# A change to a kernel

A Trainium2 kernel in raw Bass. Each change is traced through the code before it is run; then its result is given, and at the end why.

## The inputs

From the reference program:

~~~python
kernel_name = 'mk_conv_seq_d2_conv_nhwc768_r4_295d19'
~~~

The reference program's inputs, by name, type and shape:

~~~text
x: float32 [1, 48, 48, 192]
L0_conv_qkv_w: float32 [192, 576]
L0_conv_qkv_b: float32 [576]
L0_conv_proj_w: float32 [192, 192]
L0_conv_proj_b: float32 [192]
L0_conv_rel_pos_h: float32 [95, 16]
L0_conv_rel_pos_w: float32 [95, 16]
L0_conv_ln1_g: float32 [192]
L0_conv_ln1_b: float32 [192]
L0_conv_ln2_g: float32 [192]
L0_conv_ln2_b: float32 [192]
L0_conv_mlp_w1: float32 [192, 768]
L0_conv_mlp_b1: float32 [768]
L0_conv_mlp_w2: float32 [768, 192]
L0_conv_mlp_b2: float32 [192]
L1_conv_g1: float32 [192]
L1_conv_be1: float32 [192]
L1_conv_g2: float32 [192]
L1_conv_be2: float32 [192]
L1_conv_w1: float32 [8, 24, 24, 2]
L1_conv_b1: float32 [8, 24, 2]
L1_conv_w2: float32 [8, 24, 24, 2]
L1_conv_b2: float32 [8, 24, 2]
L1_conv_fc1_w: float32 [192, 768]
L1_conv_fc1_b: float32 [768]
L1_conv_fc2_w: float32 [768, 192]
L1_conv_fc2_b: float32 [192]
~~~

## The kernel

This version passes the check below. Parts that the changes do not touch are left out, as marked.

~~~python
from contextlib import ExitStack
import concourse.bass as bass
from concourse import mybir
F32 = mybir.dt.float32
F16 = mybir.dt.float16
ALU = mybir.AluOpType
ACT = mybir.ActivationFunctionType
AX = mybir.AxisListType.X
ds = bass.ds
S = 48
N = S * S
C = 192
C2 = C // 2
NH = 12
HD = C // NH
SCALE = HD ** -0.5
T = 96
NT = N // T
CT = 4
NC = NT // CT
CW = CT * T
HID = 4 * C
HM = HID // 128
KT = N // 128
QW = 2 * CW
NQ = N // QW
STEPS = NQ * KT
GS = STEPS // NQ
MP = 5
MW = 464
GT = KT // NQ
GU = GT * MP
LEAD = 15
H3 = 3
OR = 6
OT = S // OR
KF = S // 2 + 1
NB = 8
BS = C // NB
R3 = S // 3
NV = 9
QR = 3 * HD + 4 * R3
LAM = 0.01
KG = 5
G = KF // KG
EPS = 1e-5
WS = 256.0
def chunks(eng, body):
    body(0, True)
    body(1, True)
    with eng.Fori(2, NC - 1) as c:
        body(c, True)
    body(NC - 1, False)
def wait_used(eng, sem, count):
    if not (isinstance(count, int) and count <= 0):
        eng.wait_ge(sem, count)
def norm_chunk(dve, nc, src, stats, mv, rstd, dst, sem, n, dst_free, beside_root=lambda: None):
    dve.nop(nofuse=True)
    for t in range(CT):
# ... lines 60 to 66 left out
    dve.wait_ge(sem["mean"], n + 1)
    nc.vector.tensor_scalar(rstd[:, 0, :], mv[:, :, 1], EPS, None, ALU.add).then_inc(sem["var"], 1)
    beside_root()
    dve.wait_ge(sem["rstd"], n + 1)
    dst_free()
    for t in range(CT):
        ins = nc.vector.tensor_scalar(dst[:, t, :], src[:, t, :], mv[:, t, 0:1], rstd[:, 1, t:t + 1],
                                      ALU.subtract, ALU.mult)
    ins.then_inc(sem["out"], 1)
def norm_root(pool, nc, rstd, sem, n):
    pool.wait_ge(sem["var"], n + 1)
    nc.gpsimd.tensor_tensor(rstd[:, 1, :], rstd[:, 0, :], rstd[:, 2, :], ALU.pow).then_inc(sem["rstd"], 1)
def build(nc, d, out):
    ctx = ExitStack()
    with ctx:
        def sb(name, shape, dt=F32, where=ctx):
            return where.enter_context(nc.sbuf_tensor(name, shape, dt))
        def sem(name):
            return ctx.enter_context(nc.semaphore(name))
        def norm_sems(name):
            return {k: sem(f"{name}_{k}") for k in ("stats", "mean", "var", "rstd", "out")}
        kq_d = nc.dram_tensor("kq_d", (2, 2, C, N), F16).ap()
        qw_d = nc.dram_tensor("qw_d", (2, C, N), F16).ap()
        rel_d = nc.dram_tensor("rel_d", (2, NH, S, 2, N), F16).ap()
        m_d = nc.dram_tensor("m_d", (2, QW), F16).ap()
        u1_d = nc.dram_tensor("u1_d", (S, 2, KF, C), F32).ap()
        u2_d = nc.dram_tensor("u2_d", (S, 2, KF, C), F32).ap()
# ... lines 94 to 104 left out
        mask = sb("mask", [2 * S, 3])
# ... lines 106 to 110 left out
        f_wn = sb("f_wn", [C2, 2, C2])
# ... lines 112 to 119 left out
        rstd = sb("rstd", [T, 3, CT])
# ... lines 121 to 173 left out
        ps = ctx.enter_context(nc.psum_tensor("ps", [128, 8, 512], F32))
# ... lines 175 to 185 left out
        exponent = sem("exponent")
        ones_row = sem("ones_row")
        rel_in = sem("rel_in")
# ... lines 189 to 222 left out
        s_ps = sem("s_ps")
# ... lines 224 to 271 left out
        NCONST = [0]
        FIRST = 16 * 5
        def load(eng, dst, src):
            eng.dma_start(dst, src, allow_slow_non_contiguous=True).then_inc(consts, 16)
            NCONST[0] += 16
        def load_weights(eng):
            load(eng, w_proj[:, :, :], d["L0_conv_proj_w"].rearrange("(k p) n -> p k n", p=C2))
            for i, bu in enumerate(("L0_conv_mlp_b1", "L1_conv_fc1_b")):
                load(eng, b_up[i][:, :], d[bu].rearrange("(m p) -> p m", p=128))
            load(eng, gain[1][:, :], d["L0_conv_ln2_g"].rearrange("(k p) -> p k", p=C2))
            load(eng, shift[1][:, :], d["L0_conv_ln2_b"].rearrange("(k p) -> p k", p=C2))
            load(eng, gain[2][:, :], d["L1_conv_g2"].rearrange("(k p) -> p k", p=C2))
            load(eng, shift[2][:, :], d["L1_conv_be2"].rearrange("(k p) -> p k", p=C2))
            for i, nm in enumerate(("L0_conv_proj_b", "L0_conv_mlp_b2", "L1_conv_g1", "L1_conv_be1", "L1_conv_fc2_b")):
                load(eng, rows[:, i, :], d[nm].rearrange("(o c) -> o c", o=1).to_broadcast([T, C]))
        def load_transforms(eng):
            load(eng, dft_w[:, :], d["c_dft_w"])
            load(eng, idft_w[:, :], d["c_idft_w"])
            load(eng, dft_h[:, :, :], d["c_dft_h"])
            load(eng, f_b1[:, :, :].rearrange("p r k -> p (r k)"), d["f_b1"].rearrange("r (k p) -> p (r k)", p=C2))
            for r in range(2):
                load(eng, f_b2[r * S:(r + 1) * S, :], d["f_b2"][r:r + 1, :].to_broadcast([S, C]))
        def load_filters(eng, layer):
            eng.wait_ge(fw_zero, 1)
            for b in range(NB):
                p0 = (b % 4) * BS
                load(eng, f_w[p0:p0 + BS, layer, b // 4, :, p0:p0 + BS],
                     d["f_w"][layer, :, b].rearrange("r k o -> k r o"))
        def wait_consts(eng):
            eng.wait_ge(consts, ALL_CONSTS)
        ALL_CONSTS = 16 * (1 + 4 + 2 + 5 + 3 + 1 + 2 + 2 * NB)
        assert GU * 6 == 2 * GS * 5
        GROUP_K = LEAD % 5 + 5
        STORES = (16 * 4, 16 * 2)
        def units(first, last):
            at = {x: [] for x in range(2 * STEPS)}
            for x in range(2 * STEPS):
                k = x // 6 * 5 + x % 6 + LEAD
                if x % 6 < 5:
                    if not (last and k // GU >= NQ - 1):
                        at[x].append(("max", k // GU + 1, k % GU))
                elif k % GU == GROUP_K and not (last and k // GU >= NQ):
                    at[x].append(("mt", k // GU, 0))
            for q in range(NQ):
                if not (first and q == 0):
                    at[2 * q * GS + 11].append(("out", q - 1, 0))
            return at
        def chunk_of(x, c):
            return x[:, ds(c, 1), :, :, :].rearrange("p o k l t -> p (o k) l t")
        def is_at(n, head):
            return isinstance(n, int) and n == head
        def units_of(n):
            return units(is_at(n, 0), is_at(n, NH - 1))
        def flat(n):
            return [u for x in range(2 * STEPS) for u in units_of(n)[x]]
        before = [("max", 0, k) for k in range(GU)] + [("max", 1, k) for k in range(LEAD)]
        before.insert(GU + GROUP_K, ("mt", 0, 0))
        U_HEAD = len(flat(1))
        U_ALL = len(before) + len(flat(0)) + (NH - 2) * U_HEAD + len(flat(NH - 1)) + 1
        PAIRS = STEPS // 2
        def units_before(n):
            return len(before) + (0 if is_at(n, 0) else n * U_HEAD - 1)
        def units_to(n, kind, group):
            return units_before(n) + [u[:2] for u in flat(n)].index((kind, group)) + 1
        FREE_BANK = 2
        def ring_slot(n, p, u):
            if is_at(n, NH - 1) and flat(n)[u][:2] == ("out", 1):
                return FREE_BANK
            return (len(before) + (0 if is_at(n, 0) else p * U_HEAD - 1) + u) % RING
        def s4(p, s):
            return (p * STEPS + s) % 4
        RING = 3
        assert U_HEAD % RING == 0 and MW * (MP - 1) < N <= MW * MP <= 512 * MP
        POOL_TILES = 4
        AT_SLOT, PROJECT_SLOT, NORM_SLOT = 64, 72, 92
        def operand_tiles(s, i):
            b = 2 * (i % 4)
            if s % 2 == 0:
                o = [x[:, :, i * OR * S:(i + 1) * OR * S].rearrange("p n (b y) -> p b n y", b=2) for x in stage[s % 2]]
                return o, ps[0:2 * S, b:b + 2, 0:9 * S].rearrange("p b (n y) -> p b n y", n=H3)
            o = [x[:, :, :].rearrange("p n (h w) -> p (n h) w", w=S)[:, :, i * OR:(i + 1) * OR]
                 .rearrange("p x (b y) -> p x b y", b=2) for x in stage[s % 2]]
            return o, ps[0:2 * S, b:b + 2, 0:9 * S].rearrange("p b (y x) -> p x b y", y=3)
        @block.sync
        def _(sp):
            def load_x(c):
                wait_used(sp, ln1["out"], c - 1)
                sp.dma_start(xin2[c % 2][:, :, :], x_t[:, c * CT:(c + 1) * CT, :]).then_inc(x_in[c % 2], 16)
            def load_q96(k, c2):
                cols = slice(2 * c2 * CW, 2 * (c2 + 1) * CW)
                for r, part in enumerate((0, 1, 0)):
                    src = (kq_d[1, part], qw_d[part])[k][:, cols].rearrange("(x m) t -> m x t", m=2 * HD)
                    dst = q96[k][2 * HD * r:2 * HD * (r + 1), :, :, cols].rearrange("p g i t -> p (g i) t")
                    sp.dma_start(dst, src).then_inc(qw_in if k else qh_in[c2], 16)
            def load_q_rows(c2):
                for c in (2 * c2, 2 * c2 + 1):
                    sp.wait_ge(kq_out[c % 2], 64 * (c // 2 + 1))
                load_q96(0, c2)
            def load_q_columns(c2):
                for c in (2 * c2, 2 * c2 + 1):
                    sp.wait_ge(kqw_out[c % 2], 32 * (c // 2 + 1))
                load_q96(1, c2)
            def first(dst, src):
                sp.dma_start(dst, src, allow_slow_non_contiguous=True).then_inc(first_in, 16)
            load_x(0)
            first(w_qkv[0:C2, :, :], d["L0_conv_qkv_w"].rearrange("(k p) n -> p k n", p=C2))
# ... lines 378 to 383 left out
            for c in range(NC):
                if c + 3 < NC:
                    load_x(c + 3)
                sp.wait_ge(kq_lo, c * 4 + 4)
                for i in range(4):
                    dst = kq_d[i // 2, :, (i % 2) * C2:(i % 2 + 1) * C2, c * CW:(c + 1) * CW]
                    sp.dma_start(dst.rearrange("l p t -> p l t"), khl[:, c % 2, i, :, :]).then_inc(kq_out[c % 2], 16)
                if c in (2, 4):
                    load_q_rows(c // 2 - 1)
                sp.wait_ge(qw_ok, c * 2 + 2)
                for i in range(2):
                    dst = qw_d[:, i * C2:(i + 1) * C2, c * CW:(c + 1) * CW]
                    sp.dma_start(dst.rearrange("l p t -> p l t"), khlw[:, c % 2, i, :, :]).then_inc(kqw_out[c % 2], 16)
                if c in (2, 4):
                    load_q_columns(c // 2 - 1)
            load_q_rows(NC // 2 - 1)
            load_q_columns(NC // 2 - 1)
            sp.dma_start(sel[:, :, :], d["c_sel"]).then_inc(sel_in, 16)
            def load_c(n, p):
                parts = [(qc[p][0:HD, :], kq_d[1, 0:1, ds(n * HD, HD), :]),
                         (kc[p][0:HD, :], kq_d[0, 0:1, ds(n * HD, HD), :])]
                for ab in range(2):
                    parts.append((qc[p][HD + ab * S:HD + (ab + 1) * S, :], rel_d[ab, ds(n, 1), :, 0, :]))
                for dst, src in parts:
                    sp.dma_start(dst, src.rearrange("o p t -> (o p) t")).then_inc(c_in[p], 16)
            def load_k(n, p):
                for r, part in enumerate((0, 0, 1)):
                    sp.dma_start(ka[r * HD:(r + 1) * HD, p, :],
                                 kq_d[0, part:part + 1, ds(n * HD, HD), :].rearrange("o p t -> (o p) t"))\
                      .then_inc(k_in[p], 16)
            def load_qv(n, q, b):
                def rows(ab, i):
                    return rel_d[ab, ds(n, 1), i * R3:(i + 1) * R3, :, q * QW:(q + 1) * QW]\
                        .rearrange("o r h t -> (r h) o t").to_broadcast([2 * R3, 3, QW])
                v3 = qv[:, b, :, :].rearrange("p (i j) t -> p i j t", j=3)
                parts = [(qv[r * HD:(r + 1) * HD, b, :, :],
                          kq_d[1, part:part + 1, ds(n * HD, HD), q * QW:(q + 1) * QW]
                          .rearrange("o p t -> p o t").to_broadcast([HD, NV, QW]))
                         for r, part in enumerate((0, 1, 0))]
                for i in range(3):
                    r = 3 * HD
                    parts.append((v3[r:r + 2 * R3, i, :, :], rows(0, i)))
                    r += 2 * R3
                    parts.append((v3[r:r + 2 * R3, :, i, :], rows(1, i)))
                for dst, src in parts:
                    sp.dma_start(dst, src).then_inc(qv_in[b], 16)
            def m_through_dram(n, p, q, count):
                b = (p + q) % 2
                sp.wait_ge(unit_ok, count)
                sp.dma_start(m_d[b].rearrange("(k t) -> k t", t=128), mneg[:, :]).then_inc(m_out, 16)
                sp.wait_ge(m_out, 16 * (n * NQ + q + 1))
                sp.dma_start(qv[QR:QR + 1, b, :, :],
                             m_d[b:b + 1, :].unsqueeze(1).to_broadcast([1, NV, QW])).then_inc(qv_in[b], 16)
            def period(n, p):
                last = is_at(n, NH - 1)
                for q in range(1, NQ):
                    wait_used(sp, s_ps, n * STEPS + (q - 1) * GS)
                    load_qv(n, q, (p + q) % 2)
                    if q == 1 and not last:
                        load_k(n + 1, 1 - p)
                    m_through_dram(n, p, q, units_to(n, "mt", q))
                    if is_at(n, 0) and q == 1:
                        load_weights(sp)
                    if is_at(n, 0) and q == 2:
                        load_transforms(sp)
                    if is_at(n, 1):
                        load_filters(sp, q - 1)
                if last:
                    return
                if not is_at(n, NH - 2):
                    load_c(n + 2, p)
                sp.wait_ge(s_ps, n * STEPS + (NQ - 1) * GS)
                load_qv(n + 1, 0, 1 - p)
                m_through_dram(n + 1, 1 - p, 0, units_to(n, "mt", NQ))
            def store_rel(s, cols):
                heads = rel_d[s % 2, 2 * H3 * (s // 2):2 * H3 * (s // 2 + 1)]
                for hl in range(2):
                    sp.dma_start(heads[:, :, hl, cols].rearrange("(i e) r t -> (e r) i t", e=2),
                                 stage[s % 2][hl][:, :, cols]).then_inc(q_out[s % 2], 16)
            def onehot_c(p):
                sp.dma_start(kc[p][HD:HD + 2 * S, :], d["c_onehot_c"]).then_inc(onehot_c_in[p], 16)
            def onehot_k(p):
                for k in range(2):
                    for h in range(2):
                        r = 3 * HD + 2 * R3 * k + h
                        sp.dma_start(ka[r:r + 2 * R3 - 1:2, p, :], d["c_onehot"][(2 * k + h) * R3:(2 * k + h + 1) * R3, :])\
                          .then_inc(onehot_k_in[p], 16)
                sp.dma_start(ka[QR:QR + 1, p, :], d["c_onehot"][4 * R3:4 * R3 + 1, :]).then_inc(onehot_k_in[p], 16)
            onehot_c(0)
            for half in range(2):
                sp.wait_ge(op_lo, (half + 1) * OT // 2)
                store_rel(0, slice(half * N // 2, (half + 1) * N // 2))
            sp.wait_ge(op_lo, 2 * OT)
            store_rel(1, slice(0, N))
            sp.wait_ge(op_lo, 2 * OT + OT // 2)
            store_rel(2, slice(0, N // 2))
            sp.wait_ge(q_out[0], STORES[0])
            sp.wait_ge(q_out[1], STORES[1])
# ... lines 482 to 498 left out
            def two_periods(i):
                period(2 * i, 0)
                period(2 * i + 1, 1)
# ... lines 502 to 505 left out
            def load_xr(c):
                wait_used(sp, xb_ok, c)
                sp.dma_start(xin[:, :, :], x_t[:, ds(c * CT, CT), :]).then_inc(xr_in, 16)
            u1_t = u1_d.rearrange("(t a) r k c -> (a r k) t c", a=2)
            u2_t = u2_d.rearrange("(t a) r k c -> (a r k) t c", a=2)
            def store_u1(c):
                sp.wait_ge(u_ok, c + 1)
                sp.dma_start(u1_t[:, ds(c * CT, CT), :], u_sb[:, :, :]).then_inc(u_out, 16)
            def block0(c, more):
                if more:
                    load_xr(c + 1)
                if not is_at(c, 0):
                    store_u1(c - 1)
# ... lines 519 to 522 left out
            def f_load(g):
                for r in range(2):
                    sp.dma_start(f_in[r * S:(r + 1) * S, g % 2, :, :],
                                 u1_d[:, r, ds(g * KG, KG), :]).then_inc(f_in_ok[g % 2], 16)
            def f_store(g):
                sp.wait_ge(fu_ok, g + 1)
                for r in range(2):
                    sp.dma_start(u2_d[:, r, ds(g * KG, KG), :],
                                 f_u[r * S:(r + 1) * S, :, :]).then_inc(fu_out, 16)
# ... lines 532 to 539 left out
            def load_u2(c):
                wait_used(sp, iw_ps, c)
                sp.dma_start(u_sb[:, :, :], u2_t[:, ds(c * CT, CT), :]).then_inc(u2_in, 16)
            def store_out(c):
                sp.wait_ge(up1["sum"], c + 1)
                sp.dma_start(out_t[:, ds(c * CT, CT), :], y_sb[:, :, :]).then_inc(y_out, 16)
            def block1(c, more):
                if more:
                    load_u2(c + 1)
                if not is_at(c, 0):
                    store_out(c - 1)
            load_u2(0)
# ... lines 552 to 555 left out
        def _(pool):
            nc.gpsimd.memset(rstd[:, 2, :], -0.5).then_inc(exponent, 1)
            pool.wait_ge(exponent, 1)
            for i in range(2):
                nc.gpsimd.memset(xnk[i][C2:C2 + 1, :, :], 1.0)
                ins = nc.gpsimd.memset(xnt[i][C2:C2 + 1, :, :], 1.0)
            ins.then_inc(ones_row, 1)
            pool.wait_ge(ones_row, 1)
            nc.gpsimd.memset(f_w[:, :, :, :, :], 0.0).then_inc(fw_zero, 1)
            def columns_first(c):
                wait_used(pool, kqw_out[c % 2], 32 * (c // 2))
                for i in range(2):
                    pool.wait_ge(kq_lo, 4 * c + 3 + i)
                    nc.gpsimd.tensor_copy(khlw[:, c % 2, i, :, :].rearrange("p l (w h) -> p l w h", w=S),
                                          khl[:, c % 2, 2 + i, :, :].rearrange("p l (h w) -> p l w h", w=S))\
                      .then_inc(qw_ok, 1)
            norm_root(pool, nc, rstd, ln1, 0)
            norm_root(pool, nc, rstd, ln1, 1)
            pool.wait_ge(rel_in, 240)
            pool.wait_ge(ln1["rstd"], 2)
            nc.gpsimd.memset(mask[4 * HD:6 * HD, 2:3], -1.0).then_inc(halves, 1)
            pool.wait_ge(halves, 1)
            nc.gpsimd.tensor_copy(half_of[:, 1:2], mask[:, 0:1])
            nc.gpsimd.tensor_scalar(half_of[:, 0:1], mask[:, 0:1], -1.0, 1.0, ALU.mult, ALU.add).then_inc(halves, 1)
            for c in range(NC):
                if c + 2 < NC:
                    norm_root(pool, nc, rstd, ln1, c + 2)
                columns_first(c)
            pool.wait_ge(op_ps, 4 * OT)
            nc.gpsimd.memset(v_ext[:, :, :, HD:HD + 1], 1.0)
            nc.gpsimd.memset(v_ext[:, :, :, HD + 1:32], 0.0).then_inc(v_one, 1)
            pool.wait_ge(v_ok, 3 * NC)
            def copy_v(n, p):
                nc.gpsimd.tensor_copy(v_ext[:, p, :, 0:HD],
                                      v_all[:, ds(n, 1), :, :].rearrange("p o j c -> p (o j) c")).then_inc(v_in, 1)
            copy_v(0, 0)
            copy_v(1, 1)
            pool.wait_ge(w_mlp_in, 64)
            for w in w_up_f + w_dn_f:
                nc.gpsimd.tensor_scalar(w[:, :, :], w[:, :, :], WS, None, ALU.mult).then_inc(w_scaled, 1)
            pool.wait_ge(w_scaled, 4)
            for i in range(2):
# ... lines 598 to 609 left out
            def lo_of_hidden(c, sems, tiles=range(HM)):
                for m in tiles:
                    pool.wait_ge(sems["hi"], c * HM + m + 1)
                    nc.gpsimd.tensor_tensor(hid[:, m, 1, :], hid_f[:, m, :], hid[:, m, 0, :],
                                            ALU.subtract).then_inc(sems["lo"], 1)
            def residual(c):
                pool.wait_ge(xr_in, 16 * (c + 1))
                wait_used(pool, x1_ok, c)
                nc.gpsimd.tensor_tensor(xb[:, :, :], xin[:, :, :],
                                        rows[:, 0:1, :].to_broadcast([T, CT, C]), ALU.add).then_inc(xb_ok, 1)
            def bias_into(c, row, norm, done):
                pool.wait_ge(norm["out"], c + 1)
                x1_c = x1[:, ds(c * CT, CT), :]
                nc.gpsimd.tensor_tensor(x1_c, x1_c, rows[:, row:row + 1, :].to_broadcast([T, CT, C]),
                                        ALU.add).then_inc(done, 1)
            def block0(c, more):
                if more:
                    residual(c + 1)
                lo_of_hidden(c, up0)
                if more:
                    norm_root(pool, nc, rstd, ln2, c + 1)
                if not is_at(c, 0):
                    skip(c - 1)
                if more:
                    bias_into(c + 1, 1, ln2, x1b_ok)
                norm_root(pool, nc, rstd, ln3, c)
            def skip(c):
                pool.wait_ge(h1_ok, c + 1)
                nc.gpsimd.tensor_tensor(r3[:, ds(c * CT, CT), :], h1[:, :, :], y_sb[:, :, :],
                                        ALU.add).then_inc(r3_ok, 1)
            residual(0)
            norm_root(pool, nc, rstd, ln2, 0)
            bias_into(0, 1, ln2, x1b_ok)
            chunks(pool, block0)
            skip(NC - 1)
            def block1(c, more):
                lo_of_hidden(c, up1, range(POOL_TILES))
                if more:
                    norm_root(pool, nc, rstd, ln4, c + 1)
                    bias_into(c + 1, 4, ln4, x3b_ok)
            norm_root(pool, nc, rstd, ln4, 0)
            bias_into(0, 4, ln4, x3b_ok)
            chunks(pool, block1)
        @block.scalar
        def _(act):
            act.wait_ge(first_in, FIRST)
            for e in range(2):
                for r in range(3):
                    rows_re, rows_r = slice((2 * r + e) * HD, (2 * r + e + 1) * HD), slice(r * HD, (r + 1) * HD)
                    act.dma_start(rel[0][rows_re, :, :], d["c_rel_h"][rows_r]).then_inc(rel_in, 16)
                    act.dma_start(rel[1][rows_re, :, :], d["c_rel_w"][rows_r]).then_inc(rel_in, 16)
            for r in range(3):
                act.dma_start(mask[2 * HD * r:2 * HD * (r + 1), :], d["c_mask"][0:2 * HD, :]).then_inc(rel_in, 16)
            nc.scalar.activation(w_qkv[0:C2, :, C:2 * C], w_qkv[0:C2, :, C:2 * C], ACT.Copy, scale=SCALE)
            nc.scalar.activation(w_qkv[C2:C2 + 1, 1, C:2 * C], w_qkv[C2:C2 + 1, 1, C:2 * C], ACT.Copy,
                                 scale=SCALE).then_inc(wk_ok, 1)
            def in_key_order(x):
                return x.rearrange("p (j a b) -> p a j b", j=3, b=R3)
            def gain_bias(c):
                act.wait_ge(t1_ps, c + 1)
                wait_used(act, v_ps, c - 1)
                for k in range(2):
                    nc.scalar.activation(xnt[c % 2][0:C2, k, :], ps[0:C2, k, 0:CW], ACT.Identity,
                                         bias=shift[0][:, k:k + 1], scale=gain[0][:, k:k + 1])
                    nc.scalar.activation(in_key_order(xnk[c % 2][0:C2, k, :]),
                                         ps[0:C2, k, 0:CW].rearrange("p (a j b) -> p a j b", j=3, b=R3),
                                         ACT.Identity, bias=shift[0][:, k:k + 1],
                                         scale=gain[0][:, k:k + 1]).then_inc(xnt_ok, 1)
            gain_bias(0)
            def table_hi(i):
                act.wait_ge(rel_in, 240)
                nc.scalar.activation(rel_hi[i][:, :, :], rel[i][:, :, :], ACT.Copy).then_inc(rel_h16, 1)
            def table(i, e):
                act.wait_ge(rel_pair, i + 1)
                act.wait_ge(halves, 2)
                nc.scalar.activation(stat[i][:, :, e * S:(e + 1) * S], rel_hi[i][:, :, :], ACT.Copy,
                                     scale=half_of[:, e:e + 1]).then_inc(stat_done, 1)
            for c in range(NC):
                if c + 1 < NC:
                    gain_bias(c + 1)
                if c < 2:
                    table_hi(c)
                else:
                    table((c - 2) // 2, c % 2)
                wait_used(act, kq_out[c % 2], 64 * (c // 2))
                wait_used(act, qw_ok, 2 * (c - 1))
                for i in range(4):
                    act.wait_ge(kq_ps, 4 * c + i + 1)
                    nc.scalar.activation(khl[:, c % 2, i, 0, :], ps[0:C2, 2 + i, 0:CW], ACT.Copy).then_inc(kq_hi, 1)
            for p in range(2):
                act.wait_ge(kq_out[p], 64 * NC // 2)
            act.wait_ge(qw_ok, 2 * NC)
            act.wait_ge(stat_done, 4)
            for s in range(4):
                if s >= 2:
                    act.wait_ge(q_out[s % 2], STORES[s % 2])
                for i in range(OT):
                    act.wait_ge(op_ps, s * OT + i + 1)
                    out_hi, x = operand_tiles(s, i)
                    nc.scalar.activation(out_hi[0], x, ACT.Copy).then_inc(op_hi, 1)
            def attn_chunk(c):
                wait_used(act, at_ps, c)
                nc.scalar.activation(at_c[:, :, :], attn[:, ds(c * CT, CT), :], ACT.Copy).then_inc(at_ok, 1)
            def attn_transposed(c, bank=4):
                act.wait_ge(at_ps, c + 1)
                wait_used(act, pr_ps, c)
                nc.scalar.activation(at_t[:, :, :], ps[0:C2, bank:bank + 2, 0:CW], ACT.Copy).then_inc(att_ok, 1)
            def norm_transposed(c, i, ps_sem, done, bank=4):
                act.wait_ge(ps_sem, c + 1)
                wait_used(act, x_lo, c + i * NC)
                for k in range(2):
                    nc.scalar.activation(xnt_f[:, k, :], ps[0:C2, bank + k, 0:CW], ACT.Identity,
                                         bias=shift[1 + i][:, k:k + 1], scale=gain[1 + i][:, k:k + 1])\
                      .then_inc(done, 1)
                act.wait_ge(done, 2 * c + 2)
                nc.scalar.activation(chunk_of(xnt_all, c)[:, :, 0, :], xnt_f[:, :, :], ACT.Copy).then_inc(x_hi, 1)
            def period(n, p):
                for s in range(STEPS):
                    act.wait_ge(s_ps, n * STEPS + s + 1)
                    if not (is_at(n, 0) and s < 4):
                        act.wait_ge(pv_ps, n * PAIRS + (s - 4) // 2 + 1)
                    nc.scalar.activation(prob[:, s4(p, s), :].rearrange("p (a b) -> p a b", a=2),
                                         ps[:, 3 + 2 * (s % 2):5 + 2 * (s % 2), 0:CW],
                                         ACT.Exp).then_inc(p_ok, 1)
                    if s == 1 and not is_at(n, 0):
                        out_group(n - 1, 1 - p, NQ - 1)
                    elif s % GS == 1 and s > 1:
                        out_group(n, p, s // GS - 1)
                    if is_at(n, NH - 1):
                        if s == AT_SLOT // 2 - 3:
                            act.wait_ge(unit_ok, units_to(n, "out", 0))
                            attn_chunk(0)
                        if s == AT_SLOT // 2 + 1:
                            attn_transposed(0, 0)
                        if s == NORM_SLOT // 2 + 1:
                            norm_transposed(0, 0, t2_ps, xn2_ok, 0)
            def out_group(n, p, q):
                par = (NQ * p + q) % 2
                act.wait_ge(pv_ps, n * PAIRS + (q + 1) * (GS // 2))
                if q == 2:
                    act.wait_ge(unit_ps, units_to(n, "out", 0))
                elif q == 1 and not is_at(n, 0):
                    act.wait_ge(unit_ps, units_to(n, "out", -1))
                elif q == 0 and not is_at(n, 0):
                    act.wait_ge(unit_ps, units_to(n - 1, "out", 1))
                nc.scalar.activation(o_sb[:, par, :], ps[:, 7, 0:CW], ACT.Copy).then_inc(o_ok, 1)
            period(0, 0)
            period(1, 1)
# ... lines 758 to 760 left out
            wait_consts(act)
            nc.scalar.activation(f_wn[:, :, :], f_w[:, 0, :, 1, :], ACT.Copy, scale=-1.0).then_inc(fw_neg, 1)
            period(NH - 2, 0)
            period(NH - 1, 1)
            out_group(NH - 1, 1, NQ - 1)
            def gelus(c, i, sems, between):
                wait_used(act, sems["lo"], c * HM)
                def hi(m):
                    act.wait_ge(sems["act"], c * HM + m + 1)
                    nc.scalar.activation(hid[:, m, 0, :], hid_f[:, m, :], ACT.Copy).then_inc(sems["hi"], 1)
                for m in range(HM):
                    if m == 2:
# ... lines 773 to 781 left out
            def spectrum(c):
                act.wait_ge(fw_ps, c + 1)
                wait_used(act, u_out, 16 * c)
                nc.scalar.activation(u_sb[:, :, :].rearrange("p (a b) c -> p a (b c)", a=2),
                                     ps[0:4 * KF, 6:8, 0:2 * C], ACT.Copy).then_inc(u_ok, 1)
            def block0(c, more):
                if more:
                    if is_at(c, 1):
                        act.wait_ge(unit_ok, U_ALL)
                    attn_chunk(c + 1)
                gelus(c, 0, up0, lambda: attn_transposed(c + 1) if more else None)
                if not is_at(c, 0):
                    spectrum(c - 1)
                if more:
                    norm_transposed(c + 1, 0, t2_ps, xn2_ok)
            chunks(act, block0)
            spectrum(NC - 1)
            def f_transformed(g):
                act.wait_ge(fh_ps, g + 1)
                wait_used(act, f1_ps, g)
                nc.scalar.activation(f_x[:, :, :, :, :].rearrange("p a k r h -> p a (k r h)"),
                                     ps[0:C2, 0:2, 0:KG * 2 * S], ACT.Copy).then_inc(fx_ok, 1)
            def f_inverse(g):
                act.wait_ge(fi_ps, g + 1)
                wait_used(act, fu_out, 32 * g)
                nc.scalar.activation(f_u[:, 0:4, :].rearrange("p (a b) c -> p a (b c)", a=2),
                                     ps[0:2 * S, 4:6, 0:2 * C], ACT.Copy)
                nc.scalar.activation(f_u[:, 4, :], ps[0:2 * S, 6, 0:C], ACT.Copy).then_inc(fu_ok, 1)
            f_transformed(0)
            for g in range(G):
# ... lines 812 to 825 left out
            def block1(c, more):
                gelus(c, 1, up1, lambda: None)
                if more:
                    norm_transposed(c + 1, 1, t4_ps, xn4_ok)
# ... lines 830 to 832 left out
        def _(pe):
            def mm(o, l, r, start=True, stop=True):
                return nc.tensor.matmul(o, l, r, start=start, stop=stop)
            def mm_quarters(bank, w, l, r):
                for c in range(0, 128, 32):
                    ins = nc.tensor.matmul(ps[c:c + 32, bank, 0:w], l[:, c:c + 32], r, start=True, stop=True,
                                           tile_position=(0, c))
                return ins
            def transposes(src, bank):
                for k in range(2):
                    for t in range(CT):
                        ins = nc.tensor.transpose(ps[0:C2, bank + k, t * T:(t + 1) * T],
                                                  src[:, t, k * C2:(k + 1) * C2], ident[0:T, 0:T])
                return ins
            pe.wait_ge(first_in, FIRST)
            def transpose_chunk(c):
                pe.wait_ge(ln1["out"], c + 1)
                wait_used(pe, xnt_ok, 2 * c)
                transposes(xh2[c % 2], 0).then_inc(t1_ps, 1)
            transpose_chunk(0)
            pe.wait_ge(ones_row, 1)
            pe.wait_ge(wk_ok, 1)
            for c in range(NC):
# ... lines 856 to 898 left out
            def ring_unit(n, p, unit, count, slot):
# ... lines 900 to 914 left out
                elif kind == "mt":
                    pe.wait_ge(mx_red, n * NQ + group + 1)
                    nc.tensor.matmul(ps[0:GT, slot, 0:128], mx[:, q * GT:(q + 1) * GT], ident[:, :],
                                     start=True, stop=True, tile_position=(0, 0)).then_inc(unit_ps, 1)
                else:
                    pe.wait_ge(o_ok, n * NQ + group + 1)
                    for t in range(CT):
                        for c in range(0, T, 32):
# ... lines 923 to 927 left out
            def attn_transposed(c, bank=4):
                pe.wait_ge(at_ok, c + 1)
                wait_used(pe, xn2_ok, 2 * c)
                transposes(at_c, bank).then_inc(at_ps, 1)
            def project(c, bank=6):
                pe.wait_ge(att_ok, c + 1)
                for t in range(CT):
                    for k in range(2):
                        ins = mm(ps[0:T, bank + t // 2, (t % 2) * C:(t % 2 + 1) * C],
                                 at_t[:, k, t * T:(t + 1) * T], w_proj[:, k, :], start=(k == 0), stop=(k == 1))
                ins.then_inc(pr_ps, 1)
            def norm_transposed(c, norm, done, bank=4):
                pe.wait_ge(norm["out"], c + 1)
                transposes(xh2[0], bank).then_inc(done, 1)
# ... lines 942 to 946 left out
            def scores(n, p, s, j):
                k0, q = (s % GS) * 128, s // GS
                if j == 0 and (s >= 2 or not is_at(n, 0)):
                    pe.wait_ge(p_ok, n * STEPS + s - 1)
                v = (2 - s % GS // 6) * 3 + 2 - s % 3
                if s % GS == 0 and j == 0:
                    pe.wait_ge(qv_in[(p + q) % 2], 160 * (3 * (n // 2) + (3 * p + q) // 2 + 1))
                ins = mm_quarters(3 + 2 * (s % 2) + j, CW, ka[0:QR + 1, p, k0:k0 + 128],
                                  qv[0:QR + 1, (p + q) % 2, v, j * CW:(j + 1) * CW])
                if j == 1:
                    ins.then_inc(s_ps, 1)
            def values(n, p, s):
                q = s // GS
                pe.wait_ge(p_ok, n * STEPS + s + 2)
                if s % GS == 0 and not (is_at(n, 0) and q == 0):
                    pe.wait_ge(o_ok, n * NQ + q)
                for e in range(2):
                    for j in range(2):
# ... lines 965 to 970 left out
            def period(n, p):
                at, u = units_of(n), 0
                if is_at(n, 1):
                    pe.wait_ge(onehot_k_in[1], 80)
                pe.wait_ge(k_in[p], 48 * ((n // 2) + 1))
                def slot_units(x):
                    nonlocal u
                    if is_at(n, NH - 1):
                        if x == AT_SLOT:
                            pe.wait_ge(unit_ok, units_before(n) + u)
                            attn_transposed(0, 0)
                        if x == PROJECT_SLOT:
                            project(0, 0)
                        if x == NORM_SLOT:
                            pe.wait_ge(x1_ok, 1)
                            norm_transposed(0, ln2, t2_ps, 0)
                    for unit in at[x]:
                        ring_unit(n, p, unit, units_before(n) + u, ring_slot(n, p, u))
                        u += 1
                for s in range(0, STEPS, 2):
                    scores(n, p, s, 0)
                    scores(n, p, s, 1)
                    slot_units(2 * s)
                    scores(n, p, s + 1, 0)
                    slot_units(2 * s + 1)
                    scores(n, p, s + 1, 1)
                    slot_units(2 * s + 2)
                    if s == 0 and not is_at(n, 0):
                        values(n - 1, 1 - p, STEPS - 2)
                    if s == 0:
                        pe.wait_ge(v_in, n + 1)
                    else:
                        values(n, p, s - 2)
                    slot_units(2 * s + 3)
# ... lines 1005 to 1013 left out
            def up(c, i, sems, before_tile):
                x = chunk_of(xnt_all, c)
                def hi_products(m):
                    wait_used(pe, sems["act"], c * HM + m - 1 if m > 1 or not is_at(c, 0) else 0)
                    for k in range(2):
                        for part in range(2):
                            mm(ps[:, m % 2, 0:CW], w_up[i][:, k, part, m * 128:(m + 1) * 128], x[:, k, 0, :],
                               start=(k == 0 and part == 0), stop=False)
                def lo_products(m):
                    for k in range(2):
                        ins = mm(ps[:, m % 2, 0:CW], w_up[i][:, k, 0, m * 128:(m + 1) * 128], x[:, k, 1, :],
                                 start=False, stop=(k == 1))
                    ins.then_inc(sems["up_ps"], 1)
# ... lines 1027 to 1038 left out
                def hi_products(t, tiles):
                    for m in tiles:
                        for part in range(2):
                            mm(down_tile(t), hid[:, m, 0, t * T:(t + 1) * T], w_dn[i][:, part, m, :],
                               start=(m == 0 and part == 0), stop=False)
                def lo_products(t):
                    for m in range(HM):
                        ins = mm(down_tile(t), hid[:, m, 1, t * T:(t + 1) * T], w_dn[i][:, 0, m, :],
                                 start=False, stop=(m == HM - 1))
                    return ins
                def down_tile(t):
                    return ps[0:T, 2 + t // 2, (t % 2) * C:(t % 2 + 1) * C]
# ... lines 1051 to 1065 left out
            def dft(c):
                pe.wait_ge(h1_ok, c + 1)
                for j in range(2):
                    ins = mm(ps[0:4 * KF, 6 + j, 0:2 * C], dft_w[:, :],
                             h1[:, 2 * j:2 * j + 2, :].rearrange("p t c -> p (t c)"))
                ins.then_inc(fw_ps, 1)
            def block0(c, more):
                def project_next():
                    if is_at(c, 0):
                        ring_unit(NH - 1, 1, ("out", NQ - 1, 0), U_ALL - 1, FREE_BANK)
                    wait_used(pe, u_ok, c - 1)
                    project(c + 1)
# ... lines 1078 to 1091 left out
            def transform(g):
                pe.wait_ge(f_in_ok[g % 2], 32 * (g // 2 + 1))
                wait_used(pe, fx_ok, g)
                for k in range(2):
                    for f in range(KG):
                        ins = mm(ps[0:C2, k, f * 2 * S:(f + 1) * 2 * S], f_in[:, g % 2, f, k * C2:(k + 1) * C2],
                                 dft_h[:, 0, :])
                ins.then_inc(fh_ps, 1)
            def layer1(g):
                pe.wait_ge(fx_ok, g + 1)
                wait_used(pe, fa_ok, g)
                for k in range(2):
                    for r in range(2):
                        o = ps[0:C2, 2 + k, r * KG * S:(r + 1) * KG * S].rearrange("p (k h) -> p k h", h=S)
                        w_r, w_i = f_w[:, 0, k, 0, :], f_w[:, 0, k, 1, :]
                        mm(o, w_r, f_x[:, k, :, r, :], stop=False)
                        ins = mm(o, f_wn[:, k, :] if r == 0 else w_i, f_x[:, k, :, 1 - r, :], start=False)
                ins.then_inc(f1_ps, 1)
            def layer2(g):
                pe.wait_ge(fr_ok, g + 1)
                wait_used(pe, fu_ok, g)
                for f in range(KG):
                    for k in range(2):
                        o = ps[0:2 * S, 4 + f // 2, (f % 2) * C + k * C2:(f % 2) * C + (k + 1) * C2]
                        mm(o, f_a[:, k, f, :, :].rearrange("p r h -> p (r h)"), f_w[:, 1, k, 0, :], stop=False)
                        ins = mm(o, f_r[:, k, f, :, :].rearrange("p r h -> p (r h)"), f_w[:, 1, k, 1, :],
                                 start=False)
                ins.then_inc(f2_ps, 1)
            def inverse(g):
                pe.wait_ge(fo_ok, g + 1)
                for j in range(-(-KG // 2)):
                    w = min(2, KG - 2 * j)
                    ins = mm(ps[0:2 * S, 4 + j, 0:w * C], dft_h[:, 1, :],
                             f_o[:, 2 * j:2 * j + w, :].rearrange("p f c -> p (f c)"))
                ins.then_inc(fi_ps, 1)
# ... lines 1127 to 1138 left out
            def inverse_w(c):
                pe.wait_ge(u2_in, 16 * (c + 1))
                wait_used(pe, x3_ok, c)
                for j in range(2):
                    ins = mm(ps[0:T, 6 + j, 0:2 * C], idft_w[:, :],
                             u_sb[:, 2 * j:2 * j + 2, :].rearrange("p t c -> p (t c)"))
                ins.then_inc(iw_ps, 1)
            def block1(c, more):
                up(c, 1, up1, {2: lambda: inverse_w(c + 1)} if more else {})
                down(c, 1, up1, lambda: norm_transposed(c + 1, ln4, t4_ps) if more else None)
# ... lines 1149 to 1153 left out
        def _(dve):
            def norm1(c):
                dve.wait_ge(x_in[c % 2], 16 * (c // 2 + 1))
                norm_chunk(dve, nc, xin2[c % 2], stats, mv, rstd, xh2[c % 2], ln1, c,
                           lambda: wait_used(dve, t1_ps, c - 1))
            norm1(0)
            norm1(1)
            def table_parts(i):
                dve.wait_ge(rel_h16, i + 1)
                dve.wait_ge(halves, 1)
                nc.vector.scalar_tensor_tensor(out=rel_hi[i][:, :, :], in0=rel_hi[i][:, :, :],
                                               scalar=mask[:, 2:3], in1=rel[i][:, :, :],
                                               op0=ALU.mult, op1=ALU.add).then_inc(rel_pair, 1)
# ... lines 1167 to 1190 left out
            def lo_of_input(c, i):
                dve.wait_ge(x_hi, i * NC + c + 1)
                x = chunk_of(xnt_all, c)
                nc.vector.tensor_tensor(x[:, :, 1, :], xnt_f[:, :, :], x[:, :, 0, :], ALU.subtract).then_inc(x_lo, 1)
            def projected(c, bank=6):
                dve.wait_ge(pr_ps, c + 1)
                dve.wait_ge(xb_ok, c + 1)
                x1_c = x1[:, ds(c * CT, CT), :]
                nc.vector.tensor_tensor(x1_c.rearrange("p (a b) c -> p a (b c)", a=2), ps[0:T, bank:bank + 2, 0:2 * C],
                                        xb[:, :, :].rearrange("p (a b) c -> p a (b c)", a=2),
                                        ALU.add).then_inc(x1_ok, 1)
                dve.wait_ge(x1_ok, c + 1)
                norm_chunk(dve, nc, x1_c, stats, mv, rstd, xh2[0], ln2, c,
                           lambda: wait_used(dve, t2_ps, c))
            def ring_unit(n, p, unit, count, slot):
# ... lines 1206 to 1208 left out
                if kind == "max":
                    if k == 0:
                        wait_used(dve, mx_red, 0 if is_at(n, 0) and group < NQ else n * NQ + group - 2)
                    nc.vector.tensor_reduce(mx_p[:, q * GT + k // MP, k % MP:k % MP + 1], ps[:, slot, 0:min(MW, N - k % MP * MW)], AX,
                                            ALU.max).then_inc(unit_ok, 1)
# ... lines 1214 to 1217 left out
                elif kind == "mt":
                    if not (is_at(n, 0) and group == 0):
                        dve.wait_ge(m_out, 16 * (n * NQ + group))
                    nc.vector.tensor_scalar(mneg[:, :], ps[0:GT, slot, 0:128], -1.0, None,
                                            ALU.mult).then_inc(unit_ok, 1)
                else:
# ... lines 1224 to 1227 left out
                    nc.vector.reciprocal(r, o[:, :, :, HD]).then_inc(den_ok, 1)
                    dve.wait_ge(den_ok, n * NQ + group + 1)
                    a = attn[:, 2 * CT * q:2 * CT * (q + 1), ds(head * HD, HD)]
                    nc.vector.tensor_tensor(a.rearrange("p (h t) c -> p h t c", h=2), o[:, :, :, 0:HD],
                                            r.unsqueeze(3).to_broadcast([T, 2, CT, HD]),
                                            ALU.mult).then_inc(unit_ok, 1)
            def period(n, p):
                for u, unit in enumerate(flat(n)):
                    if is_at(n, NH - 1) and unit[:2] == ("out", 1):
                        projected(0, 0)
                    ring_unit(n, p, unit, units_before(n) + u, ring_slot(n, p, u))
# ... lines 1239 to 1250 left out
            def mlp_sum(c, sems, res_ok, free):
                dve.wait_ge(sems["dn_ps"], c + 1)
                dve.wait_ge(res_ok, c + 1)
                free()
                nc.vector.scalar_tensor_tensor(out=y_sb[:, :, :].rearrange("p (a b) c -> p a (b c)", a=2),
                                               in0=ps[0:T, 2:4, 0:2 * C], scalar=1 / WS,
                                               in1=x1[:, ds(c * CT, CT), :].rearrange("p (a b) c -> p a (b c)", a=2),
                                               op0=ALU.mult, op1=ALU.add).then_inc(sems["sum"], 1)
            def block0(c, more):
# ... lines 1260 to 1268 left out
                nc.vector.tensor_tensor(h1[:, :, :], xh2[1][:, :, :],
                                        rows[:, 2:3, :].to_broadcast([T, CT, C]), ALU.mult).then_inc(h1_mul, 1)
                dve.wait_ge(h1_mul, c + 1)
                nc.vector.tensor_tensor(h1[:, :, :], h1[:, :, :],
                                        rows[:, 3:4, :].to_broadcast([T, CT, C]), ALU.add).then_inc(h1_ok, 1)
            chunks(dve, block0)
            for g in range(G):
# ... lines 1276 to 1290 left out
            def lo_of_hidden(c, tiles):
                for m in tiles:
                    dve.wait_ge(up1["hi"], c * HM + m + 1)
                    nc.vector.tensor_tensor(hid[:, m, 1, :], hid_f[:, m, :], hid[:, m, 0, :],
                                            ALU.subtract).then_inc(up1["lo"], 1)
            def inverse(c, beside_root):
                dve.wait_ge(iw_ps, c + 1)
                x3_c = x1[:, ds(c * CT, CT), :]
                nc.vector.tensor_tensor(x3_c.rearrange("p (a b) c -> p a (b c)", a=2), ps[0:T, 6:8, 0:2 * C],
                                        r3[:, ds(c * CT, CT), :].rearrange("p (a b) c -> p a (b c)", a=2),
                                        ALU.add).then_inc(x3_ok, 1)
                dve.wait_ge(x3_ok, c + 1)
                norm_chunk(dve, nc, x3_c, stats, mv, rstd, xh2[0], ln4, c,
                           lambda: wait_used(dve, t4_ps, c), beside_root)
                lo_of_input(c, 1)
            def block1(c, more):
                tiles = range(POOL_TILES, HM)
                if more:
                    inverse(c + 1, lambda: lo_of_hidden(c, tiles))
                else:
                    lo_of_hidden(c, tiles)
                mlp_sum(c, up1, x3b_ok, lambda: wait_used(dve, y_out, 16 * c))
# ... lines 1313 to 1315 left out
_FLAT = ("L0_conv_qkv_w", "L0_conv_proj_w", "L0_conv_proj_b", "L0_conv_ln1_g", "L0_conv_ln1_b", "L0_conv_ln2_g",
# ... lines 1317 to 1323 left out
    mask = np.zeros((128, 3), np.float32)
# ... lines 1325 to 1363 left out
def kernel(**inputs):
# ... lines 1365 to 1373 left out
        table = np.ascontiguousarray(inputs[name])
# ... lines 1375 to 1381 left out
    d = {k: nc.dram_tensor(f"in_{k}", a.shape, mybir.dt.from_np(a.dtype), kind="ExternalInput").ap()
         for k, a in arrays.items()}
    out = nc.dram_tensor("out_0", (N, C), F32, kind="ExternalOutput").ap()
# ... lines 1385 to 1388 left out
~~~

## The check

Each version is built for the chip and then run in the instruction-level simulator with its race detector on. The run must end, and the outputs must be finite and agree with the reference within bounds. A version can fail by a data race, a semaphore race, a deadlock, NaN or inf, wrong values, a read of memory that it has not written, or a refusal by the build. The simulator fills memory that was never written with NaN and refuses most reads of bytes that still belong to an earlier tile.

## Change 1, to the kernel above

~~~diff
--- before.py
+++ after.py
@@ -334,6 +334,7 @@
         def units_to(n, kind, group):
             return units_before(n) + [u[:2] for u in flat(n)].index((kind, group)) + 1
         FREE_BANK = 2
+        M_STEP = 13
         def ring_slot(n, p, u):
             if is_at(n, NH - 1) and flat(n)[u][:2] == ("out", 1):
                 return FREE_BANK
@@ -399,19 +400,23 @@
             load_q_rows(NC // 2 - 1)
             load_q_columns(NC // 2 - 1)
             sp.dma_start(sel[:, :, :], d["c_sel"]).then_inc(sel_in, 16)
-            def load_c(n, p):
+            def load_c(n, p, step=None):
                 parts = [(qc[p][0:HD, :], kq_d[1, 0:1, ds(n * HD, HD), :]),
                          (kc[p][0:HD, :], kq_d[0, 0:1, ds(n * HD, HD), :])]
                 for ab in range(2):
                     parts.append((qc[p][HD + ab * S:HD + (ab + 1) * S, :], rel_d[ab, ds(n, 1), :, 0, :]))
-                for dst, src in parts:
+                for i, (dst, src) in enumerate(parts):
+                    if step is not None:
+                        sp.wait_ge(s_ps, step + i)
                     sp.dma_start(dst, src.rearrange("o p t -> (o p) t")).then_inc(c_in[p], 16)
-            def load_k(n, p):
+            def load_k(n, p, step=None):
                 for r, part in enumerate((0, 0, 1)):
+                    if step is not None:
+                        sp.wait_ge(s_ps, step + r)
                     sp.dma_start(ka[r * HD:(r + 1) * HD, p, :],
                                  kq_d[0, part:part + 1, ds(n * HD, HD), :].rearrange("o p t -> (o p) t"))\
                       .then_inc(k_in[p], 16)
-            def load_qv(n, q, b):
+            def load_qv(n, q, b, step=None):
                 def rows(ab, i):
                     return rel_d[ab, ds(n, 1), i * R3:(i + 1) * R3, :, q * QW:(q + 1) * QW]\
                         .rearrange("o r h t -> (r h) o t").to_broadcast([2 * R3, 3, QW])
@@ -425,7 +430,9 @@
                     parts.append((v3[r:r + 2 * R3, i, :, :], rows(0, i)))
                     r += 2 * R3
                     parts.append((v3[r:r + 2 * R3, :, i, :], rows(1, i)))
-                for dst, src in parts:
+                for i, (dst, src) in enumerate(parts):
+                    if step is not None:
+                        wait_used(sp, s_ps, step + i)
                     sp.dma_start(dst, src).then_inc(qv_in[b], 16)
             def m_through_dram(n, p, q, count):
                 b = (p + q) % 2
@@ -437,11 +444,13 @@
             def period(n, p):
                 last = is_at(n, NH - 1)
                 for q in range(1, NQ):
-                    wait_used(sp, s_ps, n * STEPS + (q - 1) * GS)
-                    load_qv(n, q, (p + q) % 2)
+                    step = n * STEPS + (q - 1) * GS
+                    load_qv(n, q, (p + q) % 2, step)
+                    m_through_dram(n, p, q, units_to(n, "mt", q))
                     if q == 1 and not last:
-                        load_k(n + 1, 1 - p)
-                    m_through_dram(n, p, q, units_to(n, "mt", q))
+                        load_k(n + 1, 1 - p, step + M_STEP)
+                    if q == 2 and not last and not is_at(n, NH - 2):
+                        load_c(n + 2, p, step + M_STEP)
                     if is_at(n, 0) and q == 1:
                         load_weights(sp)
                     if is_at(n, 0) and q == 2:
@@ -450,10 +459,7 @@
                         load_filters(sp, q - 1)
                 if last:
                     return
-                if not is_at(n, NH - 2):
-                    load_c(n + 2, p)
-                sp.wait_ge(s_ps, n * STEPS + (NQ - 1) * GS)
-                load_qv(n + 1, 0, 1 - p)
+                load_qv(n + 1, 0, 1 - p, n * STEPS + (NQ - 1) * GS)
                 m_through_dram(n + 1, 1 - p, 0, units_to(n, "mt", NQ))
             def store_rel(s, cols):
                 heads = rel_d[s % 2, 2 * H3 * (s // 2):2 * H3 * (s // 2 + 1)]
@@ -571,7 +577,7 @@
                       .then_inc(qw_ok, 1)
             norm_root(pool, nc, rstd, ln1, 0)
             norm_root(pool, nc, rstd, ln1, 1)
-            pool.wait_ge(rel_in, 240)
+            pool.wait_ge(rel_in, 48)
             pool.wait_ge(ln1["rstd"], 2)
             nc.gpsimd.memset(mask[4 * HD:6 * HD, 2:3], -1.0).then_inc(halves, 1)
             pool.wait_ge(halves, 1)
@@ -652,17 +658,18 @@
             chunks(pool, block1)
         @block.scalar
         def _(act):
+            act.wait_ge(ones_row, 1)
+            nc.scalar.activation(f_wn[:, 0, 0:4], f_wn[:, 0, 0:4], ACT.Copy)
             act.wait_ge(first_in, FIRST)
-            for e in range(2):
-                for r in range(3):
-                    rows_re, rows_r = slice((2 * r + e) * HD, (2 * r + e + 1) * HD), slice(r * HD, (r + 1) * HD)
-                    act.dma_start(rel[0][rows_re, :, :], d["c_rel_h"][rows_r]).then_inc(rel_in, 16)
-                    act.dma_start(rel[1][rows_re, :, :], d["c_rel_w"][rows_r]).then_inc(rel_in, 16)
-            for r in range(3):
-                act.dma_start(mask[2 * HD * r:2 * HD * (r + 1), :], d["c_mask"][0:2 * HD, :]).then_inc(rel_in, 16)
             nc.scalar.activation(w_qkv[0:C2, :, C:2 * C], w_qkv[0:C2, :, C:2 * C], ACT.Copy, scale=SCALE)
             nc.scalar.activation(w_qkv[C2:C2 + 1, 1, C:2 * C], w_qkv[C2:C2 + 1, 1, C:2 * C], ACT.Copy,
                                  scale=SCALE).then_inc(wk_ok, 1)
+            for i, table in enumerate(("c_rel_h", "c_rel_w")):
+                act.dma_start(rel[i][:, :, :].rearrange("p x y -> p (x y)"),
+                              d[table][0:HD].rearrange("c x y -> c (x y)").unsqueeze(0)
+                              .to_broadcast([6, HD, S * S])).then_inc(rel_in, 16)
+            act.dma_start(mask[:, :], d["c_mask"][0:2 * HD, :].unsqueeze(0).to_broadcast([3, 2 * HD, 3]))\
+               .then_inc(rel_in, 16)
             def in_key_order(x):
                 return x.rearrange("p (j a b) -> p a j b", j=3, b=R3)
             def gain_bias(c):
@@ -677,7 +684,7 @@
                                          scale=gain[0][:, k:k + 1]).then_inc(xnt_ok, 1)
             gain_bias(0)
             def table_hi(i):
-                act.wait_ge(rel_in, 240)
+                act.wait_ge(rel_in, 48)
                 nc.scalar.activation(rel_hi[i][:, :, :], rel[i][:, :, :], ACT.Copy).then_inc(rel_h16, 1)
             def table(i, e):
                 act.wait_ge(rel_pair, i + 1)
~~~

### Trace

Step 1. The hunks, in order.
- H1: adds `M_STEP = 13`.
- H2: `load_c`, `load_k`, `load_qv` take `step` and wait `s_ps >= step + i` before DMA i; touches `qc`, `kc`, `ka`, `qv`.
- H3: the same wait inside the loop of `load_qv` (nine DMAs, `qv_in`).
- H4: SP `period`: `load_k` moves behind `m_through_dram`; `load_c(n + 2, p)` moves into q = 2.
- H5: the old `load_c` and the old `s_ps` wait go; the last `load_qv` gets a step.
- H6: Pool waits `rel_in` at 48 instead of 240.
- H7: ACT gains `wait_ge(ones_row, 1)` and an in-place Copy on `f_wn[:, 0, 0:4]`; fifteen DMAs become three broadcast DMAs into `rel[0]`, `rel[1]`, `mask`.
- H8: `table_hi` waits `rel_in` at 48.

Step 2. Constants. N = 2304, NT = 24, NC = 6, CW = 384, QW = 768, NQ = 3, KT = 18, STEPS = 54, GS = 18, GT = 6, GU = 30, HD = 16, C2 = 96. The assert holds: 180 = 180. GROUP_K = 5.

Step 3. H7, the added activation. `nc.scalar.activation(f_wn[:, 0, 0:4], f_wn[:, 0, 0:4], ACT.Copy)` reads 96 partitions × 4 fp32 of `f_wn = sb("f_wn", [C2, 2, C2])`. SBUF fp32 in and out is legal for ScalarE. Who writes these bytes before this read?
The only printed writer of `f_wn` is `nc.scalar.activation(f_wn[:, :, :], f_w[:, 0, :, 1, :], ACT.Copy, scale=-1.0).then_inc(fw_neg, 1)`. It stands in the ACT stream after `period(0, 0)`, `period(1, 1)` and `wait_consts(act)`, far behind the new first instruction.
Does `ones_row` stand for a write of `f_wn`? Pool increments it with `ins.then_inc(ones_row, 1)` on the last of four memsets into `xnk[i][C2:C2 + 1]` and `xnt[i][C2:C2 + 1]`. None names `f_wn`.
The next Pool memset, `nc.gpsimd.memset(f_w[:, :, :, :, :], 0.0).then_inc(fw_zero, 1)`, zeroes `f_w`, a different tensor, and comes after `ones_row` besides. `load_filters` also fills `f_w` only.
The diff adds no memset of `f_wn`, and the Pool prologue is printed whole up to the MLP weight scaling. So the first ACT instruction reads bytes never written, on every schedule, as soon as Pool finishes four short memsets.

Step 4. What follows from that read. If the read is reported, the run ends there as a read of unwritten memory. If it only returns the NaN fill, NaN is copied back in place and the later full write of `f_wn[:, :, :]` replaces it before `layer1` uses `f_wn[:, k, :]`; it would not reach the output. The check lists a read of unwritten memory as a failure in its own right. Before the later write ACT waits on `s_ps`, which PE raises after its wait on `wk_ok`, and `wk_ok` rides on an ACT instruction behind the Copy, so no race between the two writes comes earlier.

Step 5. H7, neighbours and deadlock. Pool reaches `ones_row` after `exponent` only, which it raises itself; ACT's new wait is met. The following `act.wait_ge(first_in, FIRST)` still guards the two `w_qkv` scalings, and `wk_ok` still rides on the second. The removed block carried no waits of its own.

Step 6. H6 to H8, the count on `rel_in`. Old: 2 × 3 × 2 + 3 = 15 DMAs, 240. New: 2 + 1 = 3 DMAs, 48. Both printed waits are changed to 48, the full count, which no partial set of increments can meet. DVE's `table_parts` reads `rel[i]` and `mask[:, 2:3]` behind `rel_h16` and `halves`, both raised after a wait at 48. Pool's memset of `mask[64:96, 2:3]` follows its wait at 48, so it lands after the DMA.

Step 7. H7, shapes and values. The destination is 96 partitions × 2304; the source is [6, 16, 2304], 96 rows; the counts match. `mask` is [96, 3] against [3, 32, 3], the same three copies as before. The Trainium skill, DMA: Bandwidth & Descriptors, allows a source to repeat and warns that a small leading broadcast dim limits the engines used; for these three loads that costs speed only. Old rows (2r + e)·16 took table rows r·16; new ones all take rows 0:16. Equal only if the three blocks of `c_rel_h` and `c_rel_w` are equal. The constants are left out, so this stays open; a difference would show at the end of the run.

Step 8. H3 to H5, `load_qv`. For n = 0, q = 1: step 0, waits 0 (skipped), 1, …, 8. For q = 2: 18 … 26. For the next head: 36 … 44. The first wait equals the old one, and the rest are larger, so the overwrite of `qv[:, b]` is guarded as before. Can PE reach step + 8 without this load? PE waits `qv_in` for group q at s = q·18, when `s_ps` = step + 18. The waits end at step + 8, and `m_through_dram` needs the "mt" unit at x = 23, 59, 95 (k = 35, 65, 95), near step 11 or 12 of each group. All lie before step + 18. With symbolic n, `wait_used` emits every wait. The cycle does not form.

Step 9. H4, `load_k`. n = 0: waits 13, 14, 15, then writes `ka[:, 1]`. n = 5: waits 283 … 285; `ka[:, 1 - p]` was last read by head 4, finished at 270. PE needs `k_in` only at the next period, and the q = 1 operands are already issued, so PE passes 15 unaided. The guard is later than the old one. Last load is at n = 10 for head 11.

Step 10. H4, `load_c`. It overwrites `qc[p]`, `kc[p]`, which the "max" units of head n read. Those of group 2 have k // 30 = 1, k up to 59, slot x = 52. The "mt" unit of group 2 is at x = 59, and `m_through_dram(n, p, 2, …)` waits `unit_ok` for it just before `load_c`, as in the old order. DVE's reduces of every earlier unit are counted in that value, and the PE side of `ring_unit` is partly left out. The added waits are n·54 + 31 … 34, below 36, where PE next needs `qv_in[p]`; that load was issued earlier. The condition excludes n = 10 and 11 as before, so the `c_in` totals are unchanged. The next `load_qv` waits at 36 and up, in rising order.

Step 11. Weighing. The SP reordering closes on both races and deadlock, and the `rel_in` count is exact. The table values are open but could only fail at the final comparison. The read of `f_wn[:, 0, 0:4]` is certain on every schedule and is ACT's first instruction, with no writer before it among the printed lines. The forecast is that the run stops on a read of memory never written; a pass would need an unseen early write or a simulator that tolerates the read.

Verdict before the run: it reads memory that it has not written, or goes out of bounds (chance of passing: 13 in 100).

### Result

The version read memory that it had not written, or went out of bounds.

~~~text
RuntimeError: Attempt to read data for sbuf tensor f_wn (id: 28) accessed memory that's uninitialized
~~~

## Trying a fix

Step 3 found this fault: the uninitialized `f_wn` (id: 28) of the message is the source of the added Copy on `f_wn[:, 0, 0:4]`. A repair that keeps the Copy must supply written bytes; `rstd[:, 2, :]`, 96 by 4, is filled with -0.5 before `ones_row`.

~~~diff
--- before.py
+++ after.py
@@ -660,5 +660,5 @@
         def _(act):
             act.wait_ge(ones_row, 1)
-            nc.scalar.activation(f_wn[:, 0, 0:4], f_wn[:, 0, 0:4], ACT.Copy)
+            nc.scalar.activation(f_wn[:, 0, 0:4], rstd[:, 2, :], ACT.Copy)
             act.wait_ge(first_in, FIRST)
             nc.scalar.activation(w_qkv[0:C2, :, C:2 * C], w_qkv[0:C2, :, C:2 * C], ACT.Copy, scale=SCALE)
~~~

Pool waits `exponent` before the memsets that raise `ones_row`, so ACT's wait orders the -0.5 write before the read. No printed line rewrites `rstd[:, 2, :]`, and `f_wn` is rewritten whole before use. The early Copy stays. The remaining risk is what the first stop hid: the equality of the three table blocks, the broadcast DMAs and the moved SP loads. The `mask` use of hi and remainder rows suggests equal blocks, so a pass is likely. Chance of passing: 87 in 100.

The patched version passed the check.

The run confirms that `rstd[:, 2, :]` is written before the Copy reads it; the patched version was not run on a chip. The patch cures the fault and keeps the early Copy and the rest of the change. The kept wait on `ones_row` orders more than the new input needs, since `exponent` is raised by its memset; with the new input, ACT could wait on `exponent` instead. The table blocks agreed only as far as this check compares outputs.

## Why change 1 failed

The rule comes from the check: most inputs, this Copy's among them, must be written before they are read, even when the result is discarded. Before the change, ACT first touched `f_wn` as the destination of the whole copy from `f_w`. By the code, only the checker objects (not run on a chip). The Copy puts stale bytes back where they lay, and the later full write replaces them before `layer1` uses them.

The trace in hindsight. Step 3 decided it. The slots 23, 59, 95 and 52 of steps 8 and 10 recount correctly. Steps 3, 7 and 10 rested partly on left-out lines (unseen writers, constants, `ring_unit`). The message settles step 4: the read is reported and no unseen write precedes it. The patched version keeps the broadcast table loads and the SP reordering, which closes the doubt of step 7 for these inputs in the simulator.

To carry over. When a change adds a throwaway instruction at the head of an engine's stream, find the writer of its input bytes, in-place operands included. Check that the semaphore it waits on covers that write and does not stand only for unrelated ones.
